# A change to a kernel

A Trainium2 kernel in raw Bass. Each change is traced through the code before it is run; then its result is given, and at the end why.

## The inputs

From the reference program:

~~~python
kernel_name = 'mk_gnn_resnorm_d1_gnn_r32_ce6c53'
~~~

The reference program's inputs, by name, type and shape:

~~~text
x: float32 [3125, 128]
src: int32 [53125]
dst: int32 [53125]
edge_attr_64: float32 [53125, 64]
L0_gnn_u: float32 [1, 4]
L0_gnn_W1: float32 [192, 128]
L0_gnn_b1: float32 [128]
L0_gnn_g1: float32 [128]
L0_gnn_be1: float32 [128]
L0_gnn_W2: float32 [256, 256]
L0_gnn_b2: float32 [256]
L0_gnn_g2: float32 [256]
L0_gnn_be2: float32 [256]
L0_gnn_Wl: float32 [256, 128]
L0_gnn_bl: float32 [128]
~~~

## The kernel

This version passes the check below. Parts that the changes do not touch are left out, as marked.

~~~python
from contextlib import ExitStack
import concourse.bass as bass
from concourse import mybir
F32 = mybir.dt.float32
BF16 = mybir.dt.bfloat16
I32 = mybir.dt.int32
ALU = mybir.AluOpType
ACT = mybir.ActivationFunctionType
AX_X = mybir.AxisListType.X
P = 128
EPS = 1e-5
TINY = 1e-20
TILES = 4
GROUP = TILES * P
U = 4
KEEP = 3
WIN = 64
BEYOND = 64
WIDE = 256
EARLY = 3
QUAD = 32
def gnn_kernel(nc, E, x, xt, src, dst, dst_rows, ea, W1, b1, g1, be1, W2, b2, g2, be2, Wl, bl, out):
    N, F = x.shape
    NI, FE = ea.shape[0], ea.shape[1] // 2
    H2 = W2.shape[1] // P
    NT = 25
    PN = N // NT
    NG = NI * U
    assert F == P and FE * 2 == P and NT * PN == N and H2 == 2
    assert (NG - 1) * GROUP < E <= NG * GROUP
    YROWS = 25 * P
    NB = (N + WIDE) // WIDE
    NAGG = NB * WIDE
    assert NAGG >= N + WIN and NI % 2 == 0
    CH = 4 * PN
    CHUNKS = [(c, min(CH, N - c)) for c in range(0, N, CH)]
    NC = len(CHUNKS)
    DVE_MEAN = 2
    DVE_RELU = 4
    DVE_NORM = [0, 0, 0, 0, 2, 2, 1]
    BATCH = [(t, min(4, NT - t)) for t in range(0, NT, 4)]
    XLOADS = [BATCH[0:1], BATCH[1:2], BATCH[2:4], BATCH[4:]]
    YSAVES = [BATCH[0:2], BATCH[2:4], BATCH[4:6], BATCH[6:]]
    ytab = nc.dram_tensor("ytab", (YROWS, F), F32, kind="Internal").ap()
    h2x_dram = nc.dram_tensor("h2x_dram", (P, H2, N), F32, kind="Internal").ap()
    spill = nc.dram_tensor("spill", (NI, P, TILES * F), F32, kind="Internal").ap()
    rc_dram = nc.dram_tensor("rc_dram", (N,), F32, kind="Internal").ap()
    hot_dram = nc.dram_tensor("hot_dram", (NI, P, U * TILES * WIN), BF16, kind="Internal").ap()
    ctx = ExitStack()
    with ctx:
        def sb(name, shape, dt=F32):
            return ctx.enter_context(nc.sbuf_tensor(name, shape, dt))
        def pb(name, shape):
            return ctx.enter_context(nc.psum_tensor(name, shape, F32))
        def sem(name):
            return ctx.enter_context(nc.semaphore(name))
        GF = TILES * F
        res = sb("res", [P, NI * KEEP * GF])
        work = sb("work", [P, 6, GF])
        away = [work[:, 0, :], work[:, 1, :]]
        folded = work[:, 3, 2 * F:3 * F]
        gdiag = work[:, 3, 3 * F:4 * F]
        mx = work[:, 0:4, :]
        onesf = work[:, 3, F:2 * F]
# ... lines 65 to 70 left out
        hot = [hotb, hotb1]
        hotb2 = work[:, 5, :].bitcast(BF16).rearrange("p (q w) -> p q w", q=U)
        agg = sb("agg", [P, NAGG])
        cnt = sb("cnt", [P, NAGG])
        srci = sb("srci", [P, TILES, NG], I32)
        loc = sb("loc", [P, TILES, NG])
# ... lines 77 to 80 left out
        iota = sb("iota", [P, WIN])
        ones = sb("ones", [P, 1])
        onesb = sb("onesb", [P, P], BF16)
        epsc = sb("epsc", [P, 1])
        col = sb("col", [P, 24])
        cntc = sb("cntc", [P, NT])
        rowc = sb("rowc", [1, 4])
        rowi = sb("rowi", [1, 4], I32)
        RCN = NI // 2 - 5
        XTP = NT // RCN
        RCP = 5
        RCW = N // RCP
        CUTS = [(0, PN // 16 * 16), (PN // 16 * 16, PN)]
        NODEIN = 16 * ((H2 + len(CUTS)) * (RCN + 1) + 3 + 3 * H2)
        TAB = 16 * (len(CUTS) * len(YSAVES) + 1)
# ... lines 96 to 99 left out
        at = NI * KEEP * GF
        def tail(n):
            nonlocal at
            at -= n
            return res[:, at:at + n]
# ... lines 105 to 117 left out
        def head(n):
            nonlocal near
            near += n
            return res[:, near - n:near]
# ... lines 122 to 139 left out
        XP = 10
        XW = XP * NT
        XN = PN // XP
        XLAST = (PN - XN * XP) * NT
        w2x = agg[:, 0:H2 * P]
        h2x = agg[:, 3 * GF:3 * GF + H2 * XW]
        xgt = [agg[:, (1 + k) * GF:(2 + k) * GF] for k in range(2)]
        assert H2 * XW <= 512 and XLAST and XN % 2 == 0 and XN + 1 <= (NI * KEEP * GF - N) // (KEEP * GF) - 1
        psT = [pb(f"psT{i}", [P, 512]) for i in range(2)]
        psH = [pb(f"psH{i}", [P, GF]) for i in range(2)]
        psC = [pb(f"psC{i}", [P, GF]) for i in range(2)]
        psS = pb("psS", [P, 512])
        psX = pb("psX", [P, 512])
        psA = [psH[0], psH[1], psC[0], psC[1]]
        psP = [psH[0], psH[1], psT[0], psC[1]]
        gram = psX[:, 0:F]
        negu = psX[:, 0:F].unsqueeze(1).broadcast_to([P, TILES, F])
        COLS = [(k, min(512, NAGG - k)) for k in range(0, NAGG, 512)]
        psK = [psT[1], psC[0], psH[0]]
        assert NG <= P and WIN * U <= 512
        BANK = [psT[0], psT[1], psS] + psA
# ... lines 161 to 182 left out
        prod_ready = sem("ea_product_ready")
# ... lines 184 to 186 left out
        xg_copied = sem("x_rows_copied")
        h_ready = sem("h_ready")
        h_summed = sem("h_summed")
        grammed = sem("gram_added")
        s_folded = sem("sums_folded")
        spilled = [sem(f"spilled{p}") for p in range(2)]
        hotb_ready = sem("hotb_ready")
        cnt_ps = sem("cnt_psum_ready")
# ... lines 195 to 199 left out
        s_bn1 = sem("bn1_chain")
# ... lines 201 to 205 left out
        hot_saved = [sem(f"hot_saved{p}") for p in range(2)]
# ... lines 207 to 223 left out
        agg_set = sem("agg_preset")
# ... lines 225 to 249 left out
        C_SUM, C_G, C_BE, C_B1, C_M, C_Q, C_V, C_SD, C_R, C_S, C_T, C_U, C_AG = range(13)
        k2 = col[:, 14:20]
        rootc = col[:, 22:23]
        def c(i, n=1):
            return col[:, i:i + n]
        def resg(i, q):
            return res[:, bass.ds((i * KEEP + q) * GF, GF)]
        def slot(i, par, q):
            return resg(i, q) if q < KEEP else away[par]
        def tiles(g):
            return g.rearrange("p (j f) -> p j f", j=TILES)
        def first(i, q, back_by):
            return isinstance(i, int) and U * i + q < back_by
        def normalise(act, b, zv, zov):
            t0, n = BATCH[b]
            act.wait_ge(s_ln, b + 1)
            for t in range(t0, t0 + n - DVE_NORM[b]):
                act.activation(zov[:, t, :], zv[:, t, :], ACT.Identity, bias=nm3[0:PN, t:t + 1],
                               scale=rs3[0:PN, t:t + 1]).then_inc(s_zo, 1)
        def counts_out(q):
            q.dma_start(cntc[0:PN, :], cnt[0:1, 0:N]).then_inc(s_cc, 16)
        def counts_to_dram(q):
            q.wait_ge(s_rc, 2)
            q.dma_start(rc_dram.rearrange("(p t) -> p t", t=NT), cntc[0:PN, :]).then_inc(s_rcd, 16)
        def counts_back(q, k):
            if k == 0:
                q.wait_ge(s_rcd, 16)
                q.wait_ge(agg_set, 2)
            cut = slice(k * RCW, (k + 1) * RCW)
            q.dma_start(cnt[:, cut], rc_dram[cut].partition_broadcast(P)).then_inc(s_rcb, 16)
        def invert_counts(dve):
            dve.wait_ge(s_cc, 16)
            dve.tensor_scalar(cntc[0:PN, :], cntc[0:PN, :], 1.0, None, ALU.max).then_inc(s_rc, 1)
            dve.wait_ge(s_rc, 1)
            dve.reciprocal(cntc[0:PN, :], cntc[0:PN, :]).then_inc(s_rc, 1)
# ... lines 285 to 330 left out
        def _(sp):
# ... lines 332 to 345 left out
            def load_ea(i, par):
                if not first(i, 0, 2 * U):
                    sp.wait_ge(prod_ready, U * (i - 1))
                sp.dma_start(eat[par], ea[bass.ds(i, 1), :, :].rearrange("i p e -> (i p) e")).then_inc(ea_loaded[par], 16)
            def spill_out(i, par):
                sp.wait_ge(h_ready, U * i + U)
                sp.dma_start(spill[bass.ds(i, 1), :, :].rearrange("a p f -> (a p) f"), away[par]).then_inc(spilled[par], 16)
# ... lines 353 to 375 left out
            def load_hot(i, par):
                sp.dma_start((hotb, hotb2)[par][:, :, :].rearrange("p q w -> p (q w)"),
                             hot_dram[bass.ds(i, 1), :, :].rearrange("a p w -> (a p) w")
                             ).then_inc(hot_back[par], 16)
            def load_back(i):
                sp.wait_ge(m_ready, U * i + 1)
                sp.sem_inc(slot_passed, 1)
                sp.wait_ge(reload, 16 * (i + 1))
                sp.sem_inc(slot_passed, 1)
                sp.dma_start(resg(i, 0), spill[bass.ds(i + 1, 1), :, :].rearrange("a p f -> (a p) f")
                             ).then_inc(reload, 16)
            h2v = h2.rearrange("p (h t c) -> p h t c", h=H2, t=NT)
            xnv2 = xn[0:PN, :].rearrange("p (t f) -> p t f", t=NT)
            def load_nodes(k, half):
                for h in range(H2 if half == 0 else 0):
                    sp.dma_start(h2v[:, h, bass.ds(k * XTP, XTP), :],
                                 h2x_dram[:, h, bass.ds(k * XTP * PN, XTP * PN)].rearrange("p (t c) -> p t c", c=PN)
                                 ).then_inc(s_nodein, 16)
                if half == 1:
                    for a, b in CUTS:
                        sp.dma_start(xnv2[a:b, bass.ds(k * XTP, XTP), :],
                                     x[bass.ds(k * XTP * PN, XTP * PN), :].rearrange("(t p) f -> p t f", p=PN)[a:b]
                                     ).then_inc(s_nodein, 16)
            def load_rest():
                for h in range(H2):
                    sp.dma_start(h2v[:, h, RCN * XTP:NT, :],
                                 h2x_dram[:, h, RCN * XTP * PN:N].rearrange("p (t c) -> p t c", c=PN)
                                 ).then_inc(s_nodein, 16)
                for a, b in CUTS:
                    sp.dma_start(xnv2[a:b, RCN * XTP:NT, :],
                                 x[RCN * XTP * PN:N, :].rearrange("(t p) f -> p t f", p=PN)[a:b]).then_inc(s_nodein, 16)
            def load_weights():
                sp.dma_start(w2, W2[F:2 * F, :]).then_inc(s_nodein, 16)
                sp.dma_start(wl.rearrange("p (k c) -> p k c", k=H2), Wl.rearrange("(k p) c -> p k c", k=H2)
                             ).then_inc(s_nodein, 16)
                sp.dma_start(blr[0:PN, :], bl.partition_broadcast(PN)).then_inc(s_nodein, 16)
            sp.wait_ge(spilled[0], 8 * NI)
            for p in range(2):
                sp.wait_ge(hot_saved[p], 8 * NI)
            sp.wait_ge(cnt_ps, NI - 1)
            load_hot(0, 0)
            sp.wait_ge(prod_ready, NG)
            sp.dma_start(back, spill[0, :, :]).then_inc(reload, 16)
            load_hot(1, 1)
            spill_out(NI - 1, 1)
            with sp.If(wide < WIN):
                load_back(0)
                sp.wait_ge(cnt_whole, len(COLS))
                counts_out(sp)
                def load_step(i, par):
                    sp.wait_ge(hotf_ready, U * (i - 1))
                    sp.sem_inc(slot_passed, 1)
                    load_hot(i, par)
                    load_back(i - 1)
# ... lines 430 to 463 left out
            for b, (t, n) in enumerate(BATCH):
# ... lines 465 to 468 left out
                for c0, c1 in CUTS:
                    sp.dma_start(ov[c0:c1, t:t + n, :], zov[c0:c1, t:t + n, :]).then_inc(s_out, 16)
            sp.wait_ge(s_out, 16 * len(CUTS) * len(BATCH))
        @block.gpsimd
        def _(pool):
# ... lines 474 to 485 left out
            def gather_x(q):
                rows = slot(0, 0, q)
                for j in range(TILES):
                    pool.indirect_dma_start(
                        rows[:, j * F:(j + 1) * F], None, x,
                        bass.IndirectOffsetOnAxis(ap=srci[:, j, q:q + 1], axis=0)
                    ).then_inc(x_gathered[q], 16)
            def gather(i, q):
                g = U * i + q
                if i >= 2:
                    pool.wait_ge(h_ready, g - 2 * U + 1)
                if q == KEEP and i >= 2:
                    pool.wait_ge(spilled[i % 2], 16 * (i // 2))
                    pool.wait_ge(grammed, g - 2 * U + 1)
                    pool.wait_ge(h_summed, g - 2 * U + 1)
                if (i + 1) * KEEP * GF > NI * KEEP * GF - N and q == 0:
                    pool.wait_ge(x_ps, XN + 1)
                rows = res[:, (i * KEEP + q) * GF:(i * KEEP + q + 1) * GF] if q < KEEP else away[i % 2]
                for j in range(TILES):
                    pool.indirect_dma_start(
                        rows[:, j * F:(j + 1) * F], None, ytab,
                        bass.IndirectOffsetOnAxis(ap=srci[:, j, g:g + 1], axis=0)
                    ).then_inc(gathered[i % 2][q], 16)
            pool.wait_ge(s_src, 16)
            for q in range(EARLY):
                if q == EARLY - 1:
                    pool.wait_ge(s_yps, len(BATCH))
                gather_x(q)
            pool.wait_ge(s_tab, TAB)
# ... lines 515 to 518 left out
            def add_window(i, q):
                g = U * i + q
                base = nc.values_load(basei[0:1, bass.ds(g, 1)], engines=(mybir.EngineType.Pool,), min_val=0,
                                      max_val=N, skip_runtime_bounds_check_because="dst holds node numbers")
                pool.wait_ge(wsum_ready, g + 1)
                if not first(i, q, 1):
                    pool.wait_ge(agg_added, g)
                w = agg[:, bass.ds(base, WIN)]
                pool.tensor_tensor(w, w, wsum[:, q, :], ALU.add).then_inc(agg_added, 1)
            pool.wait_ge(s_wide, 1)
            wide = pool.value_load(rowi[0:1, 0:1], min_val=0, max_val=N)
# ... lines 530 to 546 left out
        def _(pe):
            pe.wait_ge(s_ident, 1)
            def spread_bases():
                pe.wait_ge(s_rowf, 2)
                pe.matmul(psT[0][:, 0:NG], drowb[0:NG, :], ident[0:NG, 0:NG], start=True, stop=True)
                pe.transpose(psT[1][0:1, 0:NG], rowst[0:NG, 2:3], ident[0:NG, 0:NG]).then_inc(s_rowt, 1)
            xtv = xt0.rearrange("f (t p) -> f t p", t=NT)
            LISTS = len(BATCH) - 1
# ... lines 555 to 568 left out
            pe.wait_ge(s_wsgn, 2)
            def product(i, par, nth, q):
                g = U * i + q
                if q == 0:
                    pe.wait_ge(ea_loaded[par], 16 * nth)
                pe.wait_ge(h_ready, g - U + 1)
                for b in range(2):
                    last = pe.matmul(psP[q][:, b * 2 * F:(b + 1) * 2 * F], ea_cols(par, q, b),
                                     w1e[:, :, :].rearrange("p a f -> p (a f)"), start=True, stop=True)
                last.then_inc(prod_ready, 1)
            def ea_cols(par, q, b):
                at = (q * 2 + b) * P
                return eat[par][:, at:at + P]
            def gram_step(i, par, q):
                g = U * i + q
                last_one = isinstance(i, int) and g == NG - 1
                pe.wait_ge(h_ready, g + 1)
                for j in range(TILES):
                    h = slot(i, par, q)[:, j * F:(j + 1) * F]
                    ins = pe.matmul(gram, h, h, start=(first(i, q, 1) and j == 0), stop=(last_one and j == TILES - 1))
                    if last_one:
                        last = pe.matmul(psT[0][:, 0:1], h, ones[:, :], start=False, stop=(j == TILES - 1))
                ins.then_inc(grammed, 1)
                if last_one:
                    last.then_inc(s_folded, 1)
            def turn_first(q):
                if q < EARLY:
                    pe.wait_ge(x_gathered[q], 64)
                    if q >= 2:
                        pe.wait_ge(xg_copied, q - 1)
                    for j in range(TILES):
                        last = pe.transpose(psC[q % 2][:, j * P:(j + 1) * P], slot(0, 0, q)[:, j * F:(j + 1) * F],
                                            ident[:, :])
                    last.then_inc(xg_turned, 1)
            def product_first(q):
                if q == 0:
                    pe.wait_ge(ea_loaded[0], 16)
                    pe.wait_ge(s_ysb, len(BATCH))
                if q == 2:
                    pe.wait_ge(s_idx, 1)
# ... lines 609 to 611 left out
                if q < EARLY:
                    pe.wait_ge(xg_copied, q + 1)
                    for j in range(TILES):
                        last = pe.matmul(psP[q][:, j * F:(j + 1) * F], xgt[q % 2][:, j * P:(j + 1) * P], w1x[:, :],
                                         start=False, stop=(j == TILES - 1))
                last.then_inc(prod_ready, 1)
            def counts(i, par):
                pe.wait_ge(hotb_ready, U * (i + 1))
                if not (isinstance(i, int) and i == 0):
                    pe.wait_ge(cnt_placed, i)
                for j in range(TILES):
                    last = pe.matmul(psC[0][:, 0:U * WIN].rearrange("p (q w) -> p q w", q=U), onesb[:, :],
                                     hot[par][:, :, j * WIN:(j + 1) * WIN], start=(j == 0), stop=(j == TILES - 1))
                last.then_inc(cnt_ps, 1)
            def x_product(k, n):
                if not (isinstance(k, int) and k == 0):
                    pe.wait_ge(x_out, H2 * k)
                for h in range(H2):
                    last = pe.matmul(psT[1][:, h * XW:h * XW + n * NT].rearrange("o (p t) -> o p t", t=NT), w2x[:, h * P:(h + 1) * P],
                                     xtv[:, :, bass.ds(k * XP, n)].rearrange("f t p -> f p t"), start=True, stop=True)
                last.then_inc(x_ps, 1)
            def edge_step(i, par, nth):
                for q in range(U):
                    product(i, par, nth, q)
                    gram_step(i - 1, 1 - par, q)
                counts(i, par)
            turn_first(0)
            for q in range(U):
# ... lines 640 to 651 left out
            pe.wait_ge(x_out, H2 * (XN + 1))
            pe.wait_ge(h_ready, NG - U + 1)
            for n, (c0, cw) in enumerate(COLS):
                if n >= len(psK):
                    pe.wait_ge(cnt_whole, n - len(psK) + 1)
                pe.matmul(psK[n % len(psK)][:, 0:cw], onesf, cnt[:, c0:c0 + cw], start=True, stop=True
                          ).then_inc(cnt_summed, 1)
            for q in range(U - 1):
                gram_step(NI - 1, 1, q)
            pe.wait_ge(s_folded, 1)
            pe.matmul(psT[0][:, 0:1], folded, ones[:, :], start=True, stop=False)
            gram_step(NI - 1, 1, U - 1)
            pe.wait_ge(s_uin, 1)
            pe.matmul(psX[:, 0:F], onesf, work[:, 3, 0:F], start=True, stop=True).then_inc(s_ups, 1)
            pe.wait_ge(s_wide, 1)
            wide = pe.value_load(rowi[0:1, 0:1], min_val=0, max_val=N)
            def window_sum(i, q):
                g = U * i + q
                pe.wait_ge(m_ready, g + 1)
                pe.wait_ge(hotf_ready, g + 1)
                if not first(i, q, 4):
                    pe.wait_ge(wsum_ready, g - 3)
                for j in range(TILES):
                    n = min(WIN + BEYOND, (TILES - j) * WIN)
                    last = pe.matmul(psA[q][:, 0:n], mx[:, q, j * F:(j + 1) * F], hotf[:, q, j * WIN:j * WIN + n],
                                     start=(j == 0), stop=(j == TILES - 1))
                last.then_inc(summed, 1)
            pe.wait_ge(cnt_whole, len(COLS))
            with pe.If(wide < WIN):
                for q in range(U):
# ... lines 682 to 685 left out
            with pe.Else():
                pe.wait_ge(g_base, 1)
                pe.matmul(psT[0][:, 0:NG], work[0:1, 3, F:2 * F], work[0:1, 2, 0:NG], start=True,
                          stop=True).then_inc(g_base, 1)
                with pe.Fori(0, NG) as g:
                    with pe.Fori(0, NB) as b:
# ... lines 692 to 716 left out
            def bias(b):
                for t in range(BATCH[b][1]):
                    pe.matmul(BANK[b][0:PN, t * F:(t + 1) * F], ident[0:PN, 0:PN], blr[0:PN, :], start=(t == 0),
                              stop=False)
# ... lines 721 to 725 left out
            for b, (t0, n) in enumerate(BATCH):
                pe.wait_ge(s_h2r, b + 1 if b < DVE_RELU else H2 * (b + 1) - DVE_RELU)
                pe.wait_ge(s_h2rd, min(b + 1, DVE_RELU))
                for t in range(n):
# ... lines 730 to 738 left out
        def _(act):
# ... lines 740 to 744 left out
            for b, (t, n) in enumerate(BATCH):
                act.wait_ge(s_yps, b + 1)
                act.activation(ysb[0:PN, t * F:(t + n) * F], psH[b % 2][0:PN, 0:n * F], ACT.Copy).then_inc(s_ysb, 1)
            def x_rows_out(q):
                act.wait_ge(xg_turned, q + 1)
                if q >= 2:
                    act.wait_ge(prod_ready, q - 1)
                act.activation(xgt[q % 2], psC[q % 2][:, :], ACT.Copy).then_inc(xg_copied, 1)
            def hot_out(i, par):
                act.wait_ge(hotb_ready, U * i + U)
                act.dma_start(hot_dram[bass.ds(i, 1), :, :].rearrange("a p w -> (a p) w"),
                              hot[par][:, :, :].rearrange("p q w -> p (q w)")).then_inc(hot_saved[par], 16)
            def x_product_out(k, n):
                act.wait_ge(x_ps, k + 1)
                if not (isinstance(k, int) and k == 0):
                    act.wait_ge(x_saved, 16 * k)
                for h in range(H2):
                    act.activation(h2x[:, h * XW:h * XW + n * NT], psT[1][:, h * XW:h * XW + n * NT], ACT.Copy).then_inc(x_out, 1)
                act.wait_ge(x_out, H2 * (k + 1))
                act.dma_start(h2x_dram[:, :, bass.ds(k * XW, n * NT)],
                              h2x.rearrange("p (h c) -> p h c", h=H2)[:, :, 0:n * NT]).then_inc(x_saved, 16)
            def whole_counts(n):
                c0, cw = COLS[n]
                act.wait_ge(cnt_summed, n + 1)
                act.activation(cnt[:, c0:c0 + cw], psK[n % len(psK)][:, 0:cw], ACT.Copy).then_inc(cnt_whole, 1)
            for q in range(EARLY):
                x_rows_out(q)
            hot_out(0, 0)
            act.wait_ge(s_tab, TAB)
            act.wait_ge(s_idx, 1)
            x_product_out(0, XP)
            hot_out(1, 1)
            for i in range(2, NI):
                if i <= XN + 1:
                    x_product_out(i - 1, XP if i <= XN else PN - XN * XP)
                hot_out(i, i % 2)
            for n in range(len(COLS)):
                whole_counts(n)
            def mark_edgeless(half):
                if half == 0:
                    act.wait_ge(cnt_whole, len(COLS))
                    act.wait_ge(x_saved, 16 * (XN + 1))
                cut = slice(half * NAGG // 2, (half + 1) * NAGG // 2)
                act.activation(agg[:, cut], cnt[:, cut], ACT.Relu, bias=ones[:, :], scale=-1.0).then_inc(agg_set, 1)
            mark_edgeless(0)
            mark_edgeless(1)
            act.activation(rootc, epsc[:, :], ACT.Sqrt)
            act.wait_ge(s_bn1, 4)
            act.activation(c(C_SD), c(C_V), ACT.Sqrt, bias=epsc[:, :]).then_inc(s_sqrt1, 1)
            act.wait_ge(s_wide, 1)
            wide = act.value_load(rowi[0:1, 0:1], min_val=0, max_val=N)
            def hot_rows(i, q, par, uses):
                g = U * i + q
                if q == 0:
                    act.wait_ge(hot_back[par], 16 * uses)
                if not first(i, q, 4):
                    act.wait_ge(summed, g - 3)
                act.activation(hotf[:, q, :], (hotb, hotb2)[par][:, q, :], ACT.Copy).then_inc(hotf_ready, 1)
            def window_out(i, q):
                g = U * i + q
                act.wait_ge(summed, g + 1)
                if not first(i, q, 4):
                    act.wait_ge(agg_added, g - 3)
                act.activation(wsum[:, q, :], psA[q][:, 0:WIN], ACT.Copy).then_inc(wsum_ready, 1)
            def spread_step(i, par, uses):
                for q in range(U):
                    hot_rows(i, q, par, uses)
                    if q >= 2:
                        window_out(i, q - 2)
                    elif not (isinstance(i, int) and i == 0):
                        window_out(i - 1, q + 2)
            act.wait_ge(prod_ready, NG)
            with act.If(wide < WIN):
                for par in range(2):
# ... lines 819 to 839 left out
            def relu(n):
                c0, cw = CHUNKS[n]
                for h in range(H2 if n >= DVE_RELU else 1):
                    act.activation(h2r[:, h * N + c0:h * N + c0 + cw], h2[:, h * N + c0:h * N + c0 + cw], ACT.Relu,
                                   bias=colh[:, 12 + h:13 + h], scale=colh[:, 10 + h:11 + h]).then_inc(s_h2r, 1)
# ... lines 845 to 854 left out
        def _(dve):
            chain = [0]
            def link(ins):
                chain[0] += 1
                ins.then_inc(s_dv, 1)
                dve.wait_ge(s_dv, chain[0])
            dve.memset(w1e[:, :, :], 0.0).then_inc(s_w, 1)
# ... lines 862 to 864 left out
            link(dve.tensor_scalar(sgn, sgn, -1.0, None, ALU.add))
            dve.tensor_tensor(w1x[:, :], w1x[:, :], sgn, ALU.mult).then_inc(s_wsgn, 1)
            dve.wait_ge(s_rows, 32)
            link(dve.tensor_copy(drowf[0:NG, :], drow[0:NG, :].bitcast(I32)))
            dve.tensor_copy(loc[:, :, :].rearrange("p j g -> p (j g)"), dsti.bitcast(I32))
            dve.tensor_reduce(rowst[0:NG, 0:1], drowf[0:NG, :], AX_X, ALU.min)
            link(dve.tensor_reduce(rowst[0:NG, 1:2], drowf[0:NG, :], AX_X, ALU.max))
            dve.tensor_copy(drowb[0:NG, :], rowst[0:NG, 0:1].broadcast_to([NG, P])).then_inc(s_rowf, 1)
            dve.tensor_tensor(rowst[0:NG, 2:3], rowst[0:NG, 1:2], rowst[0:NG, 0:1], ALU.subtract).then_inc(s_rowf, 1)
            dve.wait_ge(s_cols, 16 * 6)
# ... lines 875 to 882 left out
            link(dve.reciprocal(c(C_T), c(C_AG)))
            link(dve.tensor_tensor(c(C_T), c(C_T), c(C_BE), ALU.mult))
            dve.memset(psS[:, :], 0.0)
            dve.wait_ge(s_rowt, 1)
            link(dve.tensor_tensor(loc[:, :, :], loc[:, :, :], psT[0][:, 0:NG].unsqueeze(1).broadcast_to([P, TILES, NG]),
                                   ALU.subtract))
            link(dve.tensor_reduce(rowc[0:1, 0:1], psT[1][0:1, 0:NG], AX_X, ALU.max))
# ... lines 890 to 894 left out
            link(dve.tensor_reduce(rowc[0:1, 1:2], highs[:, 0:NG - U], AX_X, ALU.max))
            link(dve.tensor_scalar(rowc[0:1, 1:2], rowc[0:1, 1:2], float(WIN), rowc[0:1, 0:1], ALU.add, ALU.max))
            dve.tensor_copy(rowi[0:1, 0:1], rowc[0:1, 1:2]).then_inc(s_wide, 1)
            def onehot_b(i, par, nth, q):
                g = U * i + q
                if q == 0 and not first(i, 0, 2 * U):
                    dve.wait_ge(cnt_ps, i - 1)
                    dve.wait_ge(hot_saved[par], 16 * (nth - 1))
                dve.tensor_tensor(hot[par][:, q, :].rearrange("p (j w) -> p j w", j=TILES),
                                  iota[:, :].unsqueeze(1).broadcast_to([P, TILES, WIN]),
                                  loc[:, :, bass.ds(g, 1)].broadcast_to([P, TILES, WIN]), ALU.is_equal).then_inc(hotb_ready, 1)
            def make_h(i, par, nth, q):
                g = U * i + q
                dve.wait_ge(prod_ready, g + 1)
                if isinstance(i, int) and i == 0 and q < EARLY:
                    dve.tensor_copy(slot(i, par, q), psP[q][:, :]).then_inc(h_ready, 1)
                    return
                dve.wait_ge(gathered[par][q], 64 * (nth - 1) if par == 0 and q < EARLY else 64 * nth)
                dve.tensor_tensor(slot(i, par, q), psP[q][:, :], slot(i, par, q), ALU.add).then_inc(h_ready, 1)
            def sum_h(i, par, q):
                g = U * i + q
                dve.wait_ge(h_ready, g + 1)
                if not first(i, q, 1):
                    dve.wait_ge(h_summed, g)
                dve.tensor_tensor(psS[:, :], slot(i, par, q), psS[:, :], ALU.add).then_inc(h_summed, 1)
            def place_counts(i):
                bases = [nc.values_load(basei[0:1, bass.ds(U * i + q, 1)], engines=(mybir.EngineType.DVE,),
                                        min_val=0, max_val=N,
                                        skip_runtime_bounds_check_because="dst holds node numbers") for q in range(U)]
                dve.wait_ge(cnt_ps, i + 1)
                if not (isinstance(i, int) and i == 0):
                    dve.wait_ge(cnt_placed, i)
                for q in range(U):
                    r = QUAD * q
                    last = dve.tensor_copy(cnt[r:r + 1, bass.ds(bases[q], WIN)],
                                           psC[0][r:r + 1, q * WIN:(q + 1) * WIN])
                last.then_inc(cnt_placed, 1)
            def edge_step(i, par, nth):
                for q in range(U):
                    make_h(i, par, nth, q)
                    if not (isinstance(i, int) and i == NI - 1):
                        onehot_b(i + 1, 1 - par, nth + par, q)
                    if isinstance(i, int) and U * i + q == NG - 1:
                        break
                    sum_h(i, par, q)
                    if q == (0 if isinstance(i, int) and i == NI - 1 else 1):
                        place_counts(i)
                    if isinstance(i, int) and i == NI - 1 and q == U - 2:
                        dve.wait_ge(h_summed, NG - 1)
                        dve.tensor_reduce(folded, psS[:, :].rearrange("p (j f) -> p f j", j=TILES), AX_X, ALU.add
                                          ).then_inc(s_folded, 1)
            dve.wait_ge(s_set, 1)
            dve.wait_ge(s_idx, 1)
            for q in range(U):
                onehot_b(0, 0, 1, q)
            edge_step(0, 0, 1)
            edge_step(1, 1, 1)
            for i in range(2, NI - 1):
                edge_step(i, i % 2, i // 2 + 1)
            edge_step(NI - 1, 1, NI // 2)
            def bn(ins):
                bnc[0] += 1
                ins.then_inc(s_bn1, 1)
                dve.wait_ge(s_bn1, bnc[0])
            bnc = [0]
            dve.wait_ge(grammed, NG)
            bn(dve.scalar_tensor_tensor(out=gdiag, in0=gram, scalar=1.0 / E, in1=ident[:, :], op0=ALU.mult,
                                        op1=ALU.mult))
            dve.wait_ge(s_folded, 2)
            dve.tensor_scalar(c(C_M), psT[0][:, 0:1], 1.0 / E, None, ALU.mult)
            bn(dve.tensor_reduce(c(C_Q), gdiag, AX_X, ALU.add))
            bn(dve.scalar_tensor_tensor(out=c(C_V), in0=c(C_M), scalar=c(C_M), in1=c(C_Q), op0=ALU.mult,
                                        op1=ALU.subtract))
            bn(dve.tensor_scalar(c(C_V), c(C_V), -1.0, 0.0, ALU.mult, ALU.max))
            bn(dve.tensor_tensor(c(C_M), c(C_M), c(C_B1), ALU.add))
            bn(dve.tensor_tensor(c(C_M), c(C_B1), c(C_M), ALU.subtract))
            dve.wait_ge(s_sqrt1, 1)
            bn(dve.scalar_tensor_tensor(out=c(C_U), in0=c(C_T), scalar=c(C_SD), in1=c(C_M), op0=ALU.mult,
                                        op1=ALU.add))
            dve.tensor_scalar(work[:, 3, 0:F], ident[:, :], c(C_U), -1.0, ALU.mult, ALU.mult).then_inc(s_uin, 1)
            bn(dve.reciprocal(c(C_R), c(C_SD)))
            bn(dve.tensor_tensor(c(C_S), c(C_R), c(C_AG), ALU.mult))
            dve.wait_ge(s_ups, 1)
            def maxes(i, q):
                g = U * i + q
                if not first(i, q, 4):
                    dve.wait_ge(summed, g - 3)
                if q < KEEP:
                    hin = resg(i, q)
                else:
                    dve.wait_ge(reload, 16 * (i + 1))
                    hin = back if isinstance(i, int) and i == 0 else resg(i - 1, 0)
                dve.tensor_tensor(tiles(mx[:, q, :]), tiles(hin), negu, ALU.max).then_inc(m_ready, 1)
            def sum_step(i):
                for q in range(U):
                    maxes(i, q)
# ... lines 991 to 1030 left out
            def b2n(ins):
                bn2[0] += 1
                ins.then_inc(s_bn2, 1)
                dve.wait_ge(s_bn2, bn2[0])
# ... lines 1035 to 1063 left out
            def out_relu(b):
                t0, n = BATCH[b]
                dve.wait_ge(s_ops, b + 1)
                dve.scalar_tensor_tensor(out=z[0:PN, t0 * F:(t0 + n) * F], in0=BANK[b][0:PN, 0:n * F], scalar=0.0,
                                         in1=xn[0:PN, t0 * F:(t0 + n) * F], op0=ALU.max, op1=ALU.add).then_inc(s_z, 1)
            def row_stats(b):
                t0, n = BATCH[b]
                dve.wait_ge(s_z, b + 1)
                for t in range(t0, t0 + n):
                    ins = dve.bn_stats(b3[:, t, :], zv[:, t, :])
                ins.then_inc(s_rst, 1)
            def join_stats(b):
                t0, n = BATCH[b]
                dve.wait_ge(s_rst, b + 1)
                for t in range(t0, t0 + n):
                    ins = dve.bn_aggr(m3[:, t, :], b3[:, t, :])
                ins.then_inc(s_rag, 1)
            def rstd(b):
                t0, n = BATCH[b]
                dve.wait_ge(s_sqrt3, b + 1)
                dve.reciprocal(rs3[0:PN, t0:t0 + n], rs3[0:PN, t0:t0 + n]).then_inc(s_rs, 1)
            def shift(b):
                t0, n = BATCH[b]
                dve.wait_ge(s_rs, b + 1)
                dve.scalar_tensor_tensor(out=nm3[0:PN, t0:t0 + n], in0=m3[:, t0:t0 + n, 0], scalar=-1.0,
                                         in1=rs3[0:PN, t0:t0 + n], op0=ALU.mult, op1=ALU.mult).then_inc(s_ln, 1)
            zov = zo[0:PN, :].rearrange("p (t f) -> p t f", t=NT)
            def normalise_last(b):
                t0, n = BATCH[b]
                dve.wait_ge(s_ln, b + 1)
                for t in range(t0 + n - DVE_NORM[b], t0 + n):
                    dve.tensor_scalar(zov[:, t, :], zv[:, t, :], rs3[0:PN, t:t + 1], nm3[0:PN, t:t + 1], ALU.mult,
                                      ALU.add).then_inc(s_zod, 1)
            NBT = len(BATCH)
# ... lines 1098 to 1106 left out
_INS = ['x', 'src', 'dst', 'edge_attr_64', 'L0_gnn_W1', 'L0_gnn_b1', 'L0_gnn_g1', 'L0_gnn_be1', 'L0_gnn_W2',
        'L0_gnn_b2', 'L0_gnn_g2', 'L0_gnn_be2', 'L0_gnn_Wl', 'L0_gnn_bl']
def kernel(**inputs):
# ... lines 1110 to 1116 left out
    N, F = x.shape
    E, FE = ea.shape
    NT = 25
    NG = -(-E // GROUP)
    def whole_groups(a, fill):
        return np.concatenate([a, np.full((NG * GROUP - E,) + a.shape[1:], fill, a.dtype)])
# ... lines 1123 to 1131 left out
    laid.update((name, given[name]) for name in _INS[4:])
    for name, a in laid.items():
        a = np.ascontiguousarray(a)
        arrays[f"in_{name}"] = a
        args.append(nc.dram_tensor(f"in_{name}", a.shape, mybir.dt.from_np(a.dtype), kind="ExternalInput").ap())
    shape = inputs['x'].shape
    args.append(nc.dram_tensor("out_dram", shape, F32, kind="ExternalOutput").ap())
# ... lines 1139 to 1142 left out
~~~

## The check

Each version is built for the chip and then run in the instruction-level simulator with its race detector on. The run must end, and the outputs must be finite and agree with the reference within bounds. A version can fail by a data race, a semaphore race, a deadlock, NaN or inf, wrong values, a read of memory that it has not written, or a refusal by the build. The simulator fills memory that was never written with NaN and refuses most reads of bytes that still belong to an earlier tile.

## Change 1, to the kernel above

~~~diff
--- before.py
+++ after.py
@@ -58,7 +58,7 @@
         res = sb("res", [P, NI * KEEP * GF])
         work = sb("work", [P, 6, GF])
         away = [work[:, 0, :], work[:, 1, :]]
-        folded = work[:, 3, 2 * F:3 * F]
+        folded = [work[:, 3, 2 * F:3 * F], work[:, 3, 3 * F:4 * F]]
         gdiag = work[:, 3, 3 * F:4 * F]
         mx = work[:, 0:4, :]
         onesf = work[:, 3, F:2 * F]
@@ -84,6 +84,7 @@
         epsc = sb("epsc", [P, 1])
         col = sb("col", [P, 24])
         cntc = sb("cntc", [P, NT])
+        hsum = sb("hsum", [P, 2, U * WIN], BF16)
         rowc = sb("rowc", [1, 4])
         rowi = sb("rowi", [1, 4], I32)
         RCN = NI // 2 - 5
@@ -144,6 +145,7 @@
         w2x = agg[:, 0:H2 * P]
         h2x = agg[:, 3 * GF:3 * GF + H2 * XW]
         xgt = [agg[:, (1 + k) * GF:(2 + k) * GF] for k in range(2)]
+        sq = [agg[:, (4 + k) * GF:(5 + k) * GF] for k in range(2)]
         assert H2 * XW <= 512 and XLAST and XN % 2 == 0 and XN + 1 <= (NI * KEEP * GF - N) // (KEEP * GF) - 1
         psT = [pb(f"psT{i}", [P, 512]) for i in range(2)]
         psH = [pb(f"psH{i}", [P, GF]) for i in range(2)]
@@ -152,7 +154,7 @@
         psX = pb("psX", [P, 512])
         psA = [psH[0], psH[1], psC[0], psC[1]]
         psP = [psH[0], psH[1], psT[0], psC[1]]
-        gram = psX[:, 0:F]
+        gram = psT[0][:, F:2 * F]
         negu = psX[:, 0:F].unsqueeze(1).broadcast_to([P, TILES, F])
         COLS = [(k, min(512, NAGG - k)) for k in range(0, NAGG, 512)]
         psK = [psT[1], psC[0], psH[0]]
@@ -187,7 +189,9 @@
         xg_copied = sem("x_rows_copied")
         h_ready = sem("h_ready")
         h_summed = sem("h_summed")
-        grammed = sem("gram_added")
+        sq_ready = sem("squares_ready")
+        sq_summed = sem("squares_summed")
+        hsum_ready = sem("hot_tiles_summed")
         s_folded = sem("sums_folded")
         spilled = [sem(f"spilled{p}") for p in range(2)]
         hotb_ready = sem("hotb_ready")
@@ -412,7 +416,7 @@
             sp.wait_ge(spilled[0], 8 * NI)
             for p in range(2):
                 sp.wait_ge(hot_saved[p], 8 * NI)
-            sp.wait_ge(cnt_ps, NI - 1)
+            sp.wait_ge(hsum_ready, NI)
             load_hot(0, 0)
             sp.wait_ge(prod_ready, NG)
             sp.dma_start(back, spill[0, :, :]).then_inc(reload, 16)
@@ -492,12 +496,11 @@
                     ).then_inc(x_gathered[q], 16)
             def gather(i, q):
                 g = U * i + q
-                if i >= 2:
-                    pool.wait_ge(h_ready, g - 2 * U + 1)
-                if q == KEEP and i >= 2:
+                if i >= 2 and q == 0:
+                    pool.wait_ge(h_ready, g - U)
+                if i >= 2 and q == KEEP:
                     pool.wait_ge(spilled[i % 2], 16 * (i // 2))
-                    pool.wait_ge(grammed, g - 2 * U + 1)
-                    pool.wait_ge(h_summed, g - 2 * U + 1)
+                    pool.wait_ge(h_ready, g - U - 1)
                 if (i + 1) * KEEP * GF > NI * KEEP * GF - N and q == 0:
                     pool.wait_ge(x_ps, XN + 1)
                 rows = res[:, (i * KEEP + q) * GF:(i * KEEP + q + 1) * GF] if q < KEEP else away[i % 2]
@@ -579,18 +582,6 @@
             def ea_cols(par, q, b):
                 at = (q * 2 + b) * P
                 return eat[par][:, at:at + P]
-            def gram_step(i, par, q):
-                g = U * i + q
-                last_one = isinstance(i, int) and g == NG - 1
-                pe.wait_ge(h_ready, g + 1)
-                for j in range(TILES):
-                    h = slot(i, par, q)[:, j * F:(j + 1) * F]
-                    ins = pe.matmul(gram, h, h, start=(first(i, q, 1) and j == 0), stop=(last_one and j == TILES - 1))
-                    if last_one:
-                        last = pe.matmul(psT[0][:, 0:1], h, ones[:, :], start=False, stop=(j == TILES - 1))
-                ins.then_inc(grammed, 1)
-                if last_one:
-                    last.then_inc(s_folded, 1)
             def turn_first(q):
                 if q < EARLY:
                     pe.wait_ge(x_gathered[q], 64)
@@ -616,13 +607,10 @@
                                          start=False, stop=(j == TILES - 1))
                 last.then_inc(prod_ready, 1)
             def counts(i, par):
-                pe.wait_ge(hotb_ready, U * (i + 1))
-                if not (isinstance(i, int) and i == 0):
+                pe.wait_ge(hsum_ready, i + 1)
+                if i:
                     pe.wait_ge(cnt_placed, i)
-                for j in range(TILES):
-                    last = pe.matmul(psC[0][:, 0:U * WIN].rearrange("p (q w) -> p q w", q=U), onesb[:, :],
-                                     hot[par][:, :, j * WIN:(j + 1) * WIN], start=(j == 0), stop=(j == TILES - 1))
-                last.then_inc(cnt_ps, 1)
+                pe.matmul(psC[0][:, 0:U * WIN], onesb[:, :], hsum[:, par, :], start=True, stop=True).then_inc(cnt_ps, 1)
             def x_product(k, n):
                 if not (isinstance(k, int) and k == 0):
                     pe.wait_ge(x_out, H2 * k)
@@ -633,7 +621,6 @@
             def edge_step(i, par, nth):
                 for q in range(U):
                     product(i, par, nth, q)
-                    gram_step(i - 1, 1 - par, q)
                 counts(i, par)
             turn_first(0)
             for q in range(U):
@@ -656,11 +643,15 @@
                     pe.wait_ge(cnt_whole, n - len(psK) + 1)
                 pe.matmul(psK[n % len(psK)][:, 0:cw], onesf, cnt[:, c0:c0 + cw], start=True, stop=True
                           ).then_inc(cnt_summed, 1)
-            for q in range(U - 1):
-                gram_step(NI - 1, 1, q)
-            pe.wait_ge(s_folded, 1)
-            pe.matmul(psT[0][:, 0:1], folded, ones[:, :], start=True, stop=False)
-            gram_step(NI - 1, 1, U - 1)
+            for k in range(2):
+                pe.wait_ge(s_folded, k + 1)
+                pe.matmul(psT[0][:, k:k + 1], folded[k], ones[:, :], start=(k == 0), stop=False)
+            pe.wait_ge(h_ready, NG)
+            for j in range(TILES):
+                h = away[1][:, j * F:(j + 1) * F]
+                pe.matmul(gram, h, h, start=False, stop=False)
+                last = pe.matmul(psT[0][:, 0:1], h, ones[:, :], start=False, stop=(j == TILES - 1))
+            last.then_inc(s_folded, 1)
             pe.wait_ge(s_uin, 1)
             pe.matmul(psX[:, 0:F], onesf, work[:, 3, 0:F], start=True, stop=True).then_inc(s_ups, 1)
             pe.wait_ge(s_wide, 1)
@@ -750,8 +741,12 @@
                 if q >= 2:
                     act.wait_ge(prod_ready, q - 1)
                 act.activation(xgt[q % 2], psC[q % 2][:, :], ACT.Copy).then_inc(xg_copied, 1)
+            def squares(i, q):
+                g = U * i + q
+                act.wait_ge(h_ready, g + 1)
+                act.activation(sq[g % 2], slot(i, i % 2, q), ACT.Square).then_inc(sq_ready, 1)
             def hot_out(i, par):
-                act.wait_ge(hotb_ready, U * i + U)
+                act.wait_ge(hotb_ready, i + 1)
                 act.dma_start(hot_dram[bass.ds(i, 1), :, :].rearrange("a p w -> (a p) w"),
                               hot[par][:, :, :].rearrange("p q w -> p (q w)")).then_inc(hot_saved[par], 16)
             def x_product_out(k, n):
@@ -767,29 +762,42 @@
                 c0, cw = COLS[n]
                 act.wait_ge(cnt_summed, n + 1)
                 act.activation(cnt[:, c0:c0 + cw], psK[n % len(psK)][:, 0:cw], ACT.Copy).then_inc(cnt_whole, 1)
-            for q in range(EARLY):
-                x_rows_out(q)
+            x_rows_out(0)
+            for q in range(U):
+                if q + 1 < EARLY:
+                    x_rows_out(q + 1)
+                squares(0, q)
             hot_out(0, 0)
             act.wait_ge(s_tab, TAB)
             act.wait_ge(s_idx, 1)
-            x_product_out(0, XP)
-            hot_out(1, 1)
-            for i in range(2, NI):
+            for i in range(1, NI - 1):
+                squares(i, 0)
+                hot_out(i, i % 2)
                 if i <= XN + 1:
                     x_product_out(i - 1, XP if i <= XN else PN - XN * XP)
-                hot_out(i, i % 2)
-            for n in range(len(COLS)):
+                for q in range(1, U):
+                    squares(i, q)
+            squares(NI - 1, 0)
+            hot_out(NI - 1, 1)
+            whole_counts(0)
+            squares(NI - 1, 1)
+            for n in range(1, 5):
+                whole_counts(n)
+            squares(NI - 1, 2)
+            for n in range(5, len(COLS)):
                 whole_counts(n)
             def mark_edgeless(half):
                 if half == 0:
                     act.wait_ge(cnt_whole, len(COLS))
                     act.wait_ge(x_saved, 16 * (XN + 1))
+                else:
+                    act.wait_ge(sq_summed, NG - 1)
                 cut = slice(half * NAGG // 2, (half + 1) * NAGG // 2)
                 act.activation(agg[:, cut], cnt[:, cut], ACT.Relu, bias=ones[:, :], scale=-1.0).then_inc(agg_set, 1)
             mark_edgeless(0)
             mark_edgeless(1)
             act.activation(rootc, epsc[:, :], ACT.Sqrt)
-            act.wait_ge(s_bn1, 4)
+            act.wait_ge(s_bn1, 5)
             act.activation(c(C_SD), c(C_V), ACT.Sqrt, bias=epsc[:, :]).then_inc(s_sqrt1, 1)
             act.wait_ge(s_wide, 1)
             wide = act.value_load(rowi[0:1, 0:1], min_val=0, max_val=N)
@@ -883,6 +891,7 @@
             link(dve.reciprocal(c(C_T), c(C_AG)))
             link(dve.tensor_tensor(c(C_T), c(C_T), c(C_BE), ALU.mult))
             dve.memset(psS[:, :], 0.0)
+            dve.memset(psX[:, :], 0.0)
             dve.wait_ge(s_rowt, 1)
             link(dve.tensor_tensor(loc[:, :, :], loc[:, :, :], psT[0][:, 0:NG].unsqueeze(1).broadcast_to([P, TILES, NG]),
                                    ALU.subtract))
@@ -895,28 +904,40 @@
             link(dve.tensor_reduce(rowc[0:1, 1:2], highs[:, 0:NG - U], AX_X, ALU.max))
             link(dve.tensor_scalar(rowc[0:1, 1:2], rowc[0:1, 1:2], float(WIN), rowc[0:1, 0:1], ALU.add, ALU.max))
             dve.tensor_copy(rowi[0:1, 0:1], rowc[0:1, 1:2]).then_inc(s_wide, 1)
-            def onehot_b(i, par, nth, q):
-                g = U * i + q
-                if q == 0 and not first(i, 0, 2 * U):
+            def onehots(i):
+                if i >= 2:
+                    dve.wait_ge(hot_saved[i % 2], 16 * (i // 2))
+                dve.tensor_tensor(hot[i % 2][:, :, :].rearrange("p q (j w) -> p q j w", j=TILES),
+                                  iota[:, :].unsqueeze(1).unsqueeze(1).broadcast_to([P, U, TILES, WIN]),
+                                  loc[:, :, U * i:U * (i + 1)].rearrange("p j q -> p q j").unsqueeze(3).broadcast_to(
+                                      [P, U, TILES, WIN]), ALU.is_equal).then_inc(hotb_ready, 1)
+            def sum_hot(i):
+                if i >= 2:
                     dve.wait_ge(cnt_ps, i - 1)
-                    dve.wait_ge(hot_saved[par], 16 * (nth - 1))
-                dve.tensor_tensor(hot[par][:, q, :].rearrange("p (j w) -> p j w", j=TILES),
-                                  iota[:, :].unsqueeze(1).broadcast_to([P, TILES, WIN]),
-                                  loc[:, :, bass.ds(g, 1)].broadcast_to([P, TILES, WIN]), ALU.is_equal).then_inc(hotb_ready, 1)
+                with nc.allow_low_precision(reason="sums of four ones at most, which bf16 holds exactly"):
+                    dve.tensor_reduce(hsum[:, i % 2, :].rearrange("p (q w) -> p q w", q=U),
+                                      hot[i % 2][:, :, :].rearrange("p q (j w) -> p q w j", j=TILES), AX_X, ALU.add
+                                      ).then_inc(hsum_ready, 1)
             def make_h(i, par, nth, q):
                 g = U * i + q
-                dve.wait_ge(prod_ready, g + 1)
-                if isinstance(i, int) and i == 0 and q < EARLY:
+                if i == 0:
+                    dve.wait_ge(prod_ready, g + 1)
+                elif q == 0:
+                    dve.wait_ge(prod_ready, g + U)
+                if i == 0 and q < EARLY:
                     dve.tensor_copy(slot(i, par, q), psP[q][:, :]).then_inc(h_ready, 1)
                     return
                 dve.wait_ge(gathered[par][q], 64 * (nth - 1) if par == 0 and q < EARLY else 64 * nth)
                 dve.tensor_tensor(slot(i, par, q), psP[q][:, :], slot(i, par, q), ALU.add).then_inc(h_ready, 1)
             def sum_h(i, par, q):
-                g = U * i + q
-                dve.wait_ge(h_ready, g + 1)
-                if not first(i, q, 1):
-                    dve.wait_ge(h_summed, g)
+                dve.wait_ge(h_ready, U * i + q + 1)
                 dve.tensor_tensor(psS[:, :], slot(i, par, q), psS[:, :], ALU.add).then_inc(h_summed, 1)
+            def sum_sq(g):
+                dve.wait_ge(sq_ready, g + 1)
+                dve.tensor_tensor(psX[:, :], sq[g % 2], psX[:, :], ALU.add).then_inc(sq_summed, 1)
+            def fold(k, ps):
+                dve.tensor_reduce(folded[k], ps[:, :].rearrange("p (j f) -> p f j", j=TILES), AX_X, ALU.add
+                                  ).then_inc(s_folded, 1)
             def place_counts(i):
                 bases = [nc.values_load(basei[0:1, bass.ds(U * i + q, 1)], engines=(mybir.EngineType.DVE,),
                                         min_val=0, max_val=N,
@@ -932,37 +953,49 @@
             def edge_step(i, par, nth):
                 for q in range(U):
                     make_h(i, par, nth, q)
-                    if not (isinstance(i, int) and i == NI - 1):
-                        onehot_b(i + 1, 1 - par, nth + par, q)
-                    if isinstance(i, int) and U * i + q == NG - 1:
-                        break
+                    if q == 0:
+                        onehots(i + 1)
                     sum_h(i, par, q)
-                    if q == (0 if isinstance(i, int) and i == NI - 1 else 1):
+                    if q == 1:
+                        sum_hot(i + 1)
+                    if U * i + q:
+                        sum_sq(U * i + q - 1)
+                    if q == 1:
                         place_counts(i)
-                    if isinstance(i, int) and i == NI - 1 and q == U - 2:
-                        dve.wait_ge(h_summed, NG - 1)
-                        dve.tensor_reduce(folded, psS[:, :].rearrange("p (j f) -> p f j", j=TILES), AX_X, ALU.add
-                                          ).then_inc(s_folded, 1)
+            def last_step(i, par, nth):
+                for q in range(U - 1):
+                    make_h(i, par, nth, q)
+                    sum_h(i, par, q)
+                    sum_sq(U * i + q - 1)
+                    if q == 0:
+                        place_counts(i)
+                dve.wait_ge(h_summed, NG - 1)
+                fold(0, psS)
+                dve.wait_ge(sq_summed, NG - 2)
+                sum_sq(NG - 2)
+                dve.wait_ge(sq_summed, NG - 1)
+                fold(1, psX)
+                make_h(i, par, nth, U - 1)
             dve.wait_ge(s_set, 1)
             dve.wait_ge(s_idx, 1)
-            for q in range(U):
-                onehot_b(0, 0, 1, q)
-            edge_step(0, 0, 1)
-            edge_step(1, 1, 1)
-            for i in range(2, NI - 1):
+            onehots(0)
+            dve.wait_ge(hotb_ready, 1)
+            sum_hot(0)
+            for i in range(NI - 1):
                 edge_step(i, i % 2, i // 2 + 1)
-            edge_step(NI - 1, 1, NI // 2)
+            last_step(NI - 1, 1, NI // 2)
             def bn(ins):
                 bnc[0] += 1
                 ins.then_inc(s_bn1, 1)
                 dve.wait_ge(s_bn1, bnc[0])
             bnc = [0]
-            dve.wait_ge(grammed, NG)
+            dve.wait_ge(s_folded, 3)
             bn(dve.scalar_tensor_tensor(out=gdiag, in0=gram, scalar=1.0 / E, in1=ident[:, :], op0=ALU.mult,
                                         op1=ALU.mult))
-            dve.wait_ge(s_folded, 2)
             dve.tensor_scalar(c(C_M), psT[0][:, 0:1], 1.0 / E, None, ALU.mult)
             bn(dve.tensor_reduce(c(C_Q), gdiag, AX_X, ALU.add))
+            bn(dve.scalar_tensor_tensor(out=c(C_Q), in0=psT[0][:, 1:2], scalar=1.0 / E, in1=c(C_Q), op0=ALU.mult,
+                                        op1=ALU.add))
             bn(dve.scalar_tensor_tensor(out=c(C_V), in0=c(C_M), scalar=c(C_M), in1=c(C_Q), op0=ALU.mult,
                                         op1=ALU.subtract))
             bn(dve.tensor_scalar(c(C_V), c(C_V), -1.0, 0.0, ALU.mult, ALU.max))
~~~

### Trace

1. The hunks, in order.
- `folded` becomes a pair. The second entry is `work[:, 3, 3F:4F]`, the bytes of `gdiag`.
- New `hsum` is [P, 2, 256] BF16, and new `sq` is `agg` columns 4·GF to 6·GF.
- `gram` moves from psX to psT[0] columns 128 to 255. `grammed` goes; `sq_ready`, `sq_summed` and `hsum_ready` come.
- SP waits for `hsum_ready` NI instead of `cnt_ps`.
- Pool `gather` gets fewer and different `h_ready` waits.
- PE: `gram_step` goes, `counts` becomes one matmul, and a new tail works in psT[0].
- ACT: `squares` is added, `hot_out` and `whole_counts` are reordered, `mark_edgeless(1)` gains a wait, and the `s_bn1` threshold is 5.
- DVE: psX memset, `onehots`, `sum_hot`, `sum_sq`, `fold`, `last_step`, and one more `bn`.

2. Sizes. The split `range(1, 5)` and `range(5, len(COLS))` covers every column block once, after block 0, if there are at least five. With GF = 512, `sq` is columns 2048 to 3071. The assert `H2 * XW <= 512` puts `h2x` within 1536 to 2047, `xgt` is 512 to 1535, and `w2x` is 0 to 255. PN ≤ 128 and an even XN with XLAST nonzero fit, for instance, N = 3200: NAGG = 3328, seven blocks, so `sq` fits. For that N, the assert on XN asks for NI of at least 17, hence 18. `hsum` adds only 1 KiB.

3. Does other early data in `agg` collide with `sq`? The first write, `squares(0, 0)`, waits `h_ready` 1. That increment follows all of the DVE setup, including its wait on `s_rowt`. The closing write over `sq`, `mark_edgeless(1)`, waits `sq_summed` NG-1. Half 0 ends at 1664 in the example, below 2048. Some aliases are left out, so nothing more can be said of them.

4. Can `squares(g)` overwrite `sq[g % 2]` while `sum_sq(g-2)` reads it? DVE order is `make_h(g-1)`, `sum_h(g-1)`, `sum_sq(g-2)`, `make_h(g)`. The PSUM page of the Trainium skill calls the VectorE queue strict FIFO, and the increment sits on the engine instruction. `h_ready` g+1 therefore follows `sum_sq(g-2)`. For g = 2, `make_h(0,2)` follows `sum_sq(0)`. For g = NG-2, `make_h` follows `sum_sq(NG-4)`. The WAR is closed.

5. Accumulation into psS and psX: `wait_ge(h_summed, g)` is gone. `sum_h(g)` waits `h_ready` g+1 from `make_h(g)`, issued after `sum_h(g-1)`. `sum_sq(g-1)` stands behind that same wait and `sum_sq(g-2)` came before `make_h(g)`, so the psX read-after-write is also covered. Its data comes through `sq_ready` g. In `last_step` the loop does NG-5, NG-4 and NG-3; then `wait_ge(sq_summed, NG-2)`, `sum_sq(NG-2)`, `wait_ge(sq_summed, NG-1)` and the fold. Each group up to NG-2 is added once. The psX memset precedes linked DVE instructions. Each addition has one PSUM input and a 4-byte output, which is legal.

6. `onehots(i+1)` writes `hot` at q = 0 and `sum_hot(i+1)` reads it at q = 1 without a `hotb_ready` wait. Is that a same-engine race? Between them come `make_h(i,1)` and the `h_ready` wait in `sum_h(i,1)`. `make_h(i,1)` is behind `onehots`, so its increment covers it. The first pair has `wait_ge(hotb_ready, 1)`. Overwriting `hot[i % 2]` waits `hot_saved` 16·(i//2): i = 2 needs `hot_out(0)`, i = 3 needs `hot_out(1)`. The `hsum` slot waits `cnt_ps` i-1, which is `counts(i-2)` done. Increments are NI for both semaphores, matching SP's `wait_ge(hsum_ready, NI)` and ACT's last `hotb_ready` NI.

7. Shapes. `onehots` has three free dimensions, U × TILES × WIN; `loc` has steps 1, NG and 0. The reduce sees [P, 4, 64, 4] over the tile dimension and writes [P, 4, 64]. The SBUF page says partitions travel apart from the step pairs, and the operand page gives `tensor_tensor` three 3-D patterns, so three free dimensions fit. The BF16 sum is at most 4 and sits in `allow_low_precision`. The matmul of `onesb` with `hsum[:, par, :]` gives 256 FP32 columns, one bank, in the q,w order that `place_counts` reads.

8. Gather waits. `gathered[i % 2][q]` is shared by i and i-2, so could a later gather meet an earlier `make_h` wait? At q = 0 Pool waits `h_ready` ≥ U(i-1), meaning every `make_h` through step i-2. The following q values are issued after it. At q = 3 the away buffer was read by `squares(g-8)`, `sum_h(g-8)` and the spill. `h_ready` g-5 means `make_h(g-6)`, which follows `sum_sq(g-8)`, which waited for `squares(g-8)`. `spilled` covers the DMA. PE no longer reads that buffer until the end. No reader is left open.

9. Products. `make_h(i, ·)` waits once for `prod_ready` g+U. `product(i, 3)` needs only `make_h(i-1, 3)`, so PE can finish all four first. Each bank stays until `make_h` of its q, by `h_ready` g-U+1.

10. Can ACT's new place in the chain deadlock? At start, `x_rows_out(1)` precedes `squares(0,0)`, and `x_rows_out(2)` needs `prod_ready` 1 only. In step i, `squares(i,0)` and `hot_out(i)` need DVE work already issued. `x_product_out(i-1)` then needs `x_ps` i, while DVE at q = 2 needs `squares(i,1)` behind it. PE's products and `counts(i)` need only step i-1 of DVE, so `x_product(i-1)` issued up to the end of PE step i is safe; one delayed behind step i+1's product 2 would close a cycle. The calls are in left-out lines, so the printed code does not show their position.

11. The end. `place_counts(NI-1)` follows `sum_sq(NG-5)`, whose square precedes the waits of the last ACT part. ACT then does count 0, square 1, counts 1 to 4, square 2 and the rest. PE's counts loop itself waits for `cnt_whole` only, and so for the squares only where a count stands behind one on ACT. `sum_sq(NG-2)` comes after counts 1 to 4, which stand behind square 1 and so need no DVE work beyond `make_h(NI-1, 1)`. No cycle appears here.

12. psT[0]. `folded[0]` starts the bank after `s_folded` 1, hence after `make_h(NI-1, 2)` read it. Per the PSUM page, `first_mm` clears the bank's bits. Column 1 and columns 128 to 255 are thus overwritten by their first non-start matmul, then accumulate. Is the missing stop on `gram` harmful? The page says that on hardware `last_mm` has no observable effect and a synchronised read is allowed. Column 0 gets NG-1 groups plus the last group; column 1 gets earlier squares; the gram diagonal gets the last group's squares. `s_folded` reaches 3 only after PE waited for 2, and DVE waits 3 before touching `gdiag` or psT[0].

13. BN. Chain steps are gdiag, Q, Q plus column 1, V, clamp: five, matching ACT's `wait_ge(s_bn1, 5)`. Column 1 over E plus the last group's diagonal over E is the full second moment. psX is reused for `negu` only after `s_uin`, well past `fold(1)`.

14. Forecast. The riskiest new access is ACT's rewrite of `sq[g % 2]`, closed by `act.wait_ge(h_ready, g + 1)` together with the DVE order in step 4. The residual doubt is the unseen `x_product` placement and hidden aliases. No printed line leads to a failure, so a pass is expected.

Verdict before the run: it passes the check (chance of passing: 80 in 100).

### Result

The version passed the check. It also gave the right result on a Trainium2 chip.

## Why change 1 passed

A near version failed with a data race:

~~~text
RaceCondition: Single-core race (core 0)
READ(psX) without proper synchronization with prior op WRITE(psX) which is DVE instruction #496, but this READ is only synchronized with DVE instructions through #495.
Prior Instruction I-5368 : DVE TensorTensor wait:S[squares_ready]>=102 out=[dt.float32@psX_set:[[512, 128], [1, 512]]] in=[dt.float32@agg_set+2560:[[3328, 128], [1, 512]], dt.float32@psX_set:[[512, 128], [1, 512]]] op=AluOpType.add  update:S[squares_summed]++1
[cut]
~~~

From that version to this one:

~~~diff
--- before.py
+++ after.py
@@ -972,4 +972,5 @@
                 dve.wait_ge(h_summed, NG - 1)
                 fold(0, psS)
+                dve.wait_ge(sq_summed, NG - 2)
                 sum_sq(NG - 2)
                 dve.wait_ge(sq_summed, NG - 1)
~~~

The easiest place to break was the end of `last_step`, where the running sum in psX is read and rewritten by DVE instructions in succession. Inside the loops, `sum_h` waits on `h_ready` from a `make_h` issued after the previous `sum_sq`, so that wait covers the previous psX write too. After the loop no `make_h` comes between the last two sums: only `dve.wait_ge(h_summed, NG - 1)` and `fold(0, psS)`, and neither shows that `sum_sq(NG - 3)` has finished. `dve.wait_ge(sq_summed, NG - 2)` shows it.

The near version lacks exactly that line. Its message names the prior add waiting for `squares_ready` ≥ 102, so g = 101, reading `agg` at 2560, which is `sq[1]`. The unsynchronised reader is very likely `sum_sq(NG - 2)` with g = 102; that gives NG = 104, and the missing wait is for 102.

The rule, from the message, is that program order on DVE does not order a read after a write. The Trainium skill's VectorE page agrees that a same-engine read-after-write needs a semaphore. It also measured that one intervening DVE op removes the stale read, and `fold(0, psS)` intervenes here, so harm from the near version on a chip is unclear and not run.

The trace in hindsight. Step 5 decided it: it separates the loop's cover through `h_ready` from the explicit `wait_ge(sq_summed, NG-2)`.

Step 10 is false twice. "`x_rows_out(2)` needs `prod_ready` 1 only": it also waits for `xg_turned` 3. "behind step i+1's product 2 would close a cycle": product 2 needs only `make_h(i, 2)`, issued before the `sum_sq` that waits for `squares(i,1)`; product 3, which needs `make_h(i, 3)`, is the first that would.

Steps 3 and 10 left aliases and the `x_product` calls open because lines are left out; the pass shows that neither failed the check, and the chip run gave the right result.

To carry over. When a DVE accumulation relies on a later instruction's semaphore for its read-after-write order, check the tail after the loop, where that instruction may be missing and another wait that covers the sum (here one on the sum's own semaphore) or an explicit drain is needed.
